# A change to a kernel

A Trainium2 kernel in Tile. Each change is traced through the code before it is run; then its result is given, and at the end why.

## The inputs

From the reference program:

~~~python
kernel_name = 'mk_decoder_preln_d1_seqx_r8_d90bc3'
~~~

The reference program's inputs, by name, type and shape:

~~~text
x: float32 [64, 64, 128]
ctx_1024: float32 [64, 64, 128]
L0_attn_W_DQ: float32 [128, 32]
L0_attn_b_DQ: float32 [32]
L0_attn_W_UQ: float32 [32, 1024]
L0_attn_b_UQ: float32 [1024]
L0_attn_W_DKV: float32 [128, 32]
L0_attn_b_DKV: float32 [32]
L0_attn_W_UK: float32 [32, 1024]
L0_attn_b_UK: float32 [1024]
L0_attn_W_UV: float32 [32, 1024]
L0_attn_b_UV: float32 [1024]
L0_attn_W_QR: float32 [32, 256]
L0_attn_b_QR: float32 [256]
L0_attn_W_KR: float32 [128, 32]
L0_attn_b_KR: float32 [32]
L0_attn_W_O: float32 [1024, 128]
L0_attn_b_O: float32 [128]
L0_xattn_Wg: float32 [128, 8]
L0_xattn_bg: float32 [8]
L0_xattn_W1: float32 [8, 128, 512]
L0_xattn_b1: float32 [8, 512]
L0_xattn_W2: float32 [8, 512, 128]
L0_xattn_b2: float32 [8, 128]
L0_ffn_gate_w: float32 [32, 128]
L0_ffn_gate_bias: float32 [32]
L0_ffn_w_gate: float32 [32, 64, 128]
L0_ffn_w_up: float32 [32, 64, 128]
L0_ffn_w_down: float32 [32, 128, 64]
L0_ffn_sh_gate: float32 [128, 128]
L0_ffn_sh_up: float32 [128, 128]
L0_ffn_sh_down: float32 [128, 128]
~~~

## The kernel

This version passes the check below. Parts that the changes do not touch are left out, as marked.

~~~python
import math
from contextlib import ExitStack
import concourse.bass as bass
import concourse.tile as tile
from concourse import mybir
from concourse.masks import make_identity
from concourse._compat import with_exitstack
F32 = mybir.dt.float32
F32R = mybir.dt.float32r
BF16 = mybir.dt.bfloat16
I32 = mybir.dt.int32
U32 = mybir.dt.uint32
DRAM = bass.MemoryType.DRAM
AF = mybir.ActivationFunctionType
ALU = mybir.AluOpType
AX = mybir.AxisListType
PSUM = bass.MemoryType.PSUM
P = 128
D = 128
B, S = 64, 64
TOK = B * S
TB = 512
NBLK = TOK // TB
NB = TB // S
NT = TB // P
NTT = TOK // P
H = 8
NQ = H // 2
DC = 32
DK = DC + 1
KA = DC + 2 * DK
HG = 3
NG = (H + HG - 1) // HG
EX = 8
TOPK = 2
XT = 512
XC = XT // P
NX = (TOPK * TOK + EX * (XT - 1)) // XT
FC = 4
ER = 32
NCH = ER // 2
GR = 8
EPS = 1e-5
NEVER = -3.0e38
@with_exitstack
def decoder_kernel(ctx: ExitStack, tc: tile.TileContext, a: dict, out: bass.AP):
    nc = tc.nc
    wp = ctx.enter_context(tc.tile_pool(name="weights", bufs=1))
    sm = ctx.enter_context(tc.tile_pool(name="small", bufs=1))
    dram = ctx.enter_context(tc.tile_pool(name="dram", bufs=1, space=DRAM))
    def load(pool, name, shape, src=None, eng=None):
        t = pool.tile(shape, F32, tag=name, name=name)
        (eng or nc.sync).dma_start(out=t, in_=a[name] if src is None else src)
        return t
    def in_tiles(ap, blk):
        return ap[blk * TB : (blk + 1) * TB, :].rearrange("(n p) d -> p n d", p=P)
    xs = wp.tile([P, NTT, D], F32, tag="xs", name="xs")
    def xblk(blk):
        return xs[:, blk * NT : (blk + 1) * NT, :]
    nc.sync.dma_start(out=xblk(0), in_=in_tiles(a["x"], 0))
    ident = wp.tile([P, P], F32, tag="ident", name="ident")
    make_identity(nc, ident)
    neg_half = wp.tile([P, NT], F32, tag="neg_half", name="neg_half")
    nc.gpsimd.memset(neg_half, -0.5)
    def per_row(ap, shape):
        return ap.unsqueeze(ap.ndim).to_broadcast(shape)
    def pair(pool, name, shape):
        return [pool.tile(shape, F32R, tag=name + x, name=name + x) for x in "hl"]
    def split(hi, lo, src, hi_eng=None, lo_eng=None):
        if hi_eng is nc.vector:
            nc.vector.tensor_copy(hi, src)
        else:
            nc.scalar.copy(hi, src)
        (lo_eng or nc.vector).tensor_tensor(lo, src, hi, ALU.subtract)
    def mm3(out, w, x, start, stop):
        nc.tensor.matmul(out, lhsT=w[0], rhs=x[0], start=start, stop=False)
        nc.tensor.matmul(out, lhsT=w[0], rhs=x[1], start=False, stop=False)
        nc.tensor.matmul(out, lhsT=w[1], rhs=x[0], start=False, stop=stop)
    def moments(x):
        nt = x.shape[1]
        stats = sm.tile([P, NT, 6], F32, tag="stats", name="stats", bufs=2)
        mv = sm.tile([P, NT, 2], F32, tag="mv", name="mv", bufs=3)
        for n in range(nt):
            nc.vector.bn_stats(stats[:, n, :], x[:, n, :])
            nc.vector.bn_aggr(mv[:, n, :], stats[:, n, :])
        ve = sm.tile([P, NT], F32, tag="ve", name="ve", bufs=2)
        nc.vector.tensor_scalar(ve[:, 0:nt], mv[:, 0:nt, 1], EPS, None, ALU.add)
        rstd = sm.tile([P, NT], F32, tag="rstd", name="rstd", bufs=3)
        nc.gpsimd.tensor_tensor(rstd[:, 0:nt], ve[:, 0:nt], neg_half[:, 0:nt], ALU.pow)
        return mv, rstd
    def scaled(x, mv, rstd, pool, tag, bufs):
        xn = pool.tile([P, x.shape[1], D], F32, tag=tag, name=tag, bufs=bufs)
        for n in range(x.shape[1]):
            nc.vector.tensor_scalar(xn[:, n, :], x[:, n, :], mv[:, n, 0:1], rstd[:, n : n + 1], ALU.subtract, ALU.mult)
        return xn
    def scaled_act(x, mv, rstd, pool, tag, bufs):
        n = x.shape[1]
        off = sm.tile([P, NT], F32, tag="off", name="off", bufs=2)
        nc.vector.scalar_tensor_tensor(off[:, 0:n], mv[:, 0:n, 0], -1.0, rstd[:, 0:n], ALU.mult, ALU.mult)
        xn = pool.tile([P, n, D], F32, tag=tag, name=tag, bufs=bufs)
        for i in range(n):
            nc.scalar.activation(
                xn[:, i, :], x[:, i, :], AF.Identity, bias=off[:, i : i + 1], scale=rstd[:, i : i + 1]
            )
        return xn
    def transposed(src, ps, tag, cols=NT):
        pt = ps.tile([D, cols * P], F32, tag=tag, name="pt")
        for n in range(cols):
            nc.tensor.transpose(pt[:, n * P : (n + 1) * P], src[:, n, :], ident)
        return pt
    def transposed_back(yT, ps, tag, cols=NT):
        pt = ps.tile([P, cols, D], F32, tag=tag, name="pt")
        for n in range(cols):
            nc.tensor.transpose(pt[:, n, :], yT[:, n * P : (n + 1) * P], ident)
        return pt
    def drain(g):
        for _ in g:
            pass
    def together(main, n_main, side, n_side):
        done = 0
        for i, _ in enumerate(main):
            while side is not None and done < (i + 1) * n_side / n_main:
                if next(side, "end") == "end":
                    side = None
                done += 1
        if side is not None:
            drain(side)
    slots = dram.tile([NX * XT, D], F32, tag="slots", name="slots")
    results = dram.tile([NX * XT, D], F32, tag="results", name="results")
    slot = [wp.tile([P, NTT], U32, tag=f"slot{k}", name=f"slot{k}") for k in range(TOPK)]
    weight = [wp.tile([P, NTT], F32, tag=f"weight{k}", name=f"weight{k}") for k in range(TOPK)]
    expert = wp.tile([P, NX], I32, tag="expert", name="expert")
    tri = wp.tile([P, EX * EX], F32, tag="tri", name="tri")
    ctx_a = ExitStack()
    wa = ctx_a.enter_context(tc.tile_pool(name="attn_w", bufs=1))
    aa = ctx_a.enter_context(tc.tile_pool(name="attn_a", bufs=2))
    ps = ctx_a.enter_context(tc.tile_pool(name="ps_attn", bufs=1, space=PSUM))
    rt = ctx_a.enter_context(tc.tile_pool(name="route", bufs=1))
    ctx_p = ExitStack()
    prep = ctx_p.enter_context(tc.tile_pool(name="prep", bufs=1))
# ... lines 141 to 147 left out
    m = prep.tile([P, H, KA], F32, tag="m_f", name="m_f")
# ... lines 149 to 161 left out
    vo = wa.tile([S + 1, NQ, D], F32, tag="vo", name="vo")
    b_k = wa.tile([HG * DK, NG], F32, tag="b_k", name="b_k")
    bs_k = prep.tile([KA, H], F32, tag="bs_k", name="bs_k")
    def context(blk):
        t = rt.tile([D, TB], F32, tag="ctx", name="ctx", bufs=3)
        nc.sync.dma_start(out=t, in_=a["ctxT"][:, blk * TB : (blk + 1) * TB])
        return t
# ... lines 169 to 172 left out
    def groups():
        return [(g, HG * g, min(HG, H - HG * g)) for g in range(NG)]
    UB = 2
    units = [[0], [1]] + [[b, b + 1] for b in range(2, NBLK, UB)]
    kz2 = [wa.tile([KA, H, UB * NB, S], F32R, tag="kz0", name="kz0")]
    cq2 = [wa.tile([KA, UB * NB, 2, S], F32R, tag=f"cq{k}", name=f"cq{k}") for k in range(2)]
    zb2 = [wa.tile([P, UB * NB, 2, DC], F32, tag=f"zb{k}", name=f"zb{k}") for k in range(2)]
    az3 = [wa.tile([S + 1, NQ, P], F32, tag=f"az{k}", name=f"az{k}") for k in range(3)]
    def blank(k, eng):
        eng.memset(cq2[k].bitcast(F32)[:, :, 1, :], 0.0)
        eng.memset(zb2[k], 0.0)
    def place(blk):
        return (0 if blk < 2 else blk // UB % 2), blk % UB * NB
    def seqs(blk):
        return slice(place(blk)[1], place(blk)[1] + NB)
    SL = 5
    agenda = {}
    def plan(at, fn, *args):
        agenda.setdefault(at, []).append((fn, args))
    def prepare_scores():
        for i in range(2):
            hs = slice(i * H // 2, (i + 1) * H // 2)
            pm = ps.tile([DC, H // 2, KA], F32, tag="a", name="pm", bufs=2)
# ... lines 196 to 200 left out
        pb = ps.tile([KA, H], F32, tag="e", name="pbs")
# ... lines 202 to 204 left out
    def prepare_packed():
        once = slice(DC, DC + DK)
        for t, ts in zip(m_hl, ms_hl):
            nc.gpsimd.tensor_copy(t, ts[:, :, once])
        pb = ps.tile([HG * DK, NG, HG], F32, tag="e", name="pb")
        for g, h, n in groups():
            nc.tensor.matmul(
                pb[0 : n * DK, g, 0:n], lhsT=w1q[:, h : h + n, :].rearrange("p h c -> p (h c)"),
                rhs=b_uk[:, h : h + n], start=True, stop=True,
            )
        for g, h, n in groups():
            t = prep.tile([HG * DK, HG], F32, tag="b_own", name="b_own", bufs=NG)
            nc.vector.tensor_tensor(t[0 : n * DK, 0:n], pb[0 : n * DK, g, 0:n], own[0 : n * DK, 0:n], ALU.mult)
            nc.vector.tensor_reduce(b_k[0 : n * DK, g : g + 1], t[0 : n * DK, 0:n], AX.X, ALU.add)
    def prepare_values():
        pv = ps.tile([S, NQ, D], F32, tag="a", name="pv", bufs=2)
        for q in range(NQ):
            for j in range(2):
                h = 2 * q + j
                nc.tensor.matmul(pv[:, q, :], lhsT=w_uv[:, h, :], rhs=w_o[:, h, :], start=j == 0, stop=j == 1)
        nc.scalar.copy(vo[0:S], pv)
    def prepare_offset():
        pb = ps.tile([1, D], F32, tag="e", name="pbx")
        for h in range(H):
            nc.tensor.matmul(pb, lhsT=b_uv[:, h : h + 1], rhs=w_o[:, h, :], start=h == 0, stop=False)
        for q in range(NQ):
            nc.tensor.matmul(pb, lhsT=b_v[0:S], rhs=vo[0:S, q, :], start=False, stop=q == NQ - 1)
        nc.vector.tensor_tensor(vo[S : S + 1, 0, :], pb, b_o, ALU.add)
    lns, xTs, zs, held = {}, {}, {}, {}
    def ln_moments(blk, part):
        if part == 0:
            lns[blk] = [
                sm.tile(s, F32, tag=n, name=n, bufs=3)
                for n, s in (("l_stats", [P, NT, 6]), ("l_mv", [P, NT, 2]), ("l_rstd", [P, NT]), ("l_off", [P, NT]))
            ]
        stats, mv, rstd, off = lns[blk]
        if part < 2:
            for n in range(2 * part, 2 * part + 2):
                nc.vector.bn_stats(stats[:, n, :], xblk(blk)[:, n, :])
        elif part == 2:
            for n in range(NT):
                nc.vector.bn_aggr(mv[:, n, :], stats[:, n, :])
            nc.vector.tensor_scalar(rstd, mv[:, :, 1], EPS, None, ALU.add)
            nc.gpsimd.tensor_tensor(rstd, rstd, neg_half, ALU.pow)
        else:
            nc.vector.scalar_tensor_tensor(off, mv[:, :, 0], -1.0, rstd, ALU.mult, ALU.mult)
    def ln_scale(blk, part):
        if part == 0:
            held["xn", blk] = aa.tile([P, NT, D], F32, tag="xn", name="xn", bufs=1)
        _, _, rstd, off = lns[blk]
        for n in range(2 * part, 2 * part + 2):
            nc.scalar.activation(
                held["xn", blk][:, n, :], xblk(blk)[:, n, :], AF.Identity, bias=off[:, n : n + 1],
                scale=rstd[:, n : n + 1],
            )
    def x_turned(blk, part):
        if part == 0:
            held["x", blk] = transposed_in(held.pop(("xn", blk)))
        elif part == 1:
            xTs[blk] = aa.tile([D, TB], F32, tag="xT", name="xT", bufs=2)
            nc.scalar.copy(xTs[blk], held.pop(("x", blk)))
    def transposed_in(xn):
        pt = ps.tile([D, TB], F32, tag="a", name="pt", bufs=2)
        for n in range(NT):
            nc.tensor.transpose(pt[:, n * P : (n + 1) * P], xn[:, n, :], ident)
        return pt
    def queries(blk, part):
        cq = cq2[place(blk)[0]][:, seqs(blk), 0, :]
        if part == 0:
            pq = held["q", blk] = ps.tile([KA, NB, S], F32, tag="a", name="pq", bufs=2)
            nc.tensor.matmul(pq.rearrange("p b t -> p (b t)"), lhsT=w_cq, rhs=xTs[blk], start=True, stop=True)
        elif part == 1:
            nc.scalar.activation(cq, held["q", blk], AF.Identity, bias=b_cq[0:KA])
        else:
            pq = held.pop(("q", blk))
            nc.vector.scalar_tensor_tensor(cq[0:DC], pq[0:DC], b_cq[0:DC], cq[0:DC], ALU.add, ALU.subtract)
    def latents(blk, part):
        unit = blk // UB if blk > 1 else -blk
        if part == 0:
            if unit not in zs:
                zs.clear()
                zs[unit] = aa.tile([P, UB, TB], F32R, tag="z", name="z", bufs=1)
            pz = held["z", blk] = ps.tile([P, TB], F32, tag="a", name="pz", bufs=2)
            nc.tensor.matmul(pz, lhsT=w_z, rhs=xTs[blk], start=True, stop=True)
        z = zs[unit][:, blk % UB]
        if part == 1:
            nc.scalar.activation(z, held["z", blk], AF.Identity, bias=b_z)
        elif part == 2:
            pz = held.pop(("z", blk))
            nc.vector.scalar_tensor_tensor(z[S:P], pz[S:P], b_z[S:P], z[S:P], ALU.add, ALU.subtract)
    def head_keys(h, part):
        kz = kz2[0][:, h, seqs(0), :]
        if part == 0:
            pk = held["k", h] = ps.tile([KA, NB, S], F32, tag="a", name="pks", bufs=2)
            o, z = pk.rearrange("p b t -> p (b t)"), zs[0]
            nc.tensor.matmul(o, lhsT=ms_hl[0][:, h, :], rhs=z[:, 0], start=True, stop=False)
            nc.tensor.matmul(o, lhsT=ms_hl[1][0:S, h, :], rhs=z[0:S, 0], start=False, stop=True)
        elif part == 1:
            nc.scalar.activation(kz, held["k", h], AF.Identity, bias=bs_k[:, h : h + 1])
        else:
            pk = held.pop(("k", h))
            r = slice(2 * DC, KA - 1)
            nc.vector.scalar_tensor_tensor(kz[r], pk[r], bs_k[r, h : h + 1], kz[r], ALU.add, ALU.subtract)
    def group_keys(u, g, i, part):
        h0, hn = HG * g, min(HG, H - HG * g)
        unit, rows, b = units[u], hn * DK, b_k[0 : hn * DK, g : g + 1]
        if part == 0:
            if i == 0:
                held["kk", u, g] = [
                    aa.tile([HG * DK, UB, TB], F32R, tag=f"kk{x}", name=f"kk{x}", bufs=2) for x in "hl"
                ]
            pk = held["pk", u, g, i] = ps.tile([HG * DK, TB], F32, tag="a", name="pk", bufs=2)
            w = [t[:, h0 : h0 + hn, :].rearrange("p h c -> p (h c)") for t in m_hl]
            z = zs[unit[0] // UB if unit[0] > 1 else -unit[0]][:, unit[i] % UB]
            nc.tensor.matmul(pk[0:rows], lhsT=w[0], rhs=z, start=True, stop=False)
            nc.tensor.matmul(pk[0:rows], lhsT=w[1][0:S], rhs=z[0:S], start=False, stop=True)
        elif part == 1:
            nc.scalar.activation(
                held["kk", u, g][0][0:rows, i], held["pk", u, g, i][0:rows], AF.Identity, bias=b
            )
        else:
            pk, kk = held.pop(("pk", u, g, i)), held["kk", u, g]
            nc.vector.scalar_tensor_tensor(kk[1][0:rows, i], pk[0:rows], b, kk[0][0:rows, i], ALU.add, ALU.subtract)
            if i == len(unit) - 1:
                n, kz = len(unit), kz2[place(unit[0])[0]]
                all_seqs = slice(seqs(unit[0]).start, seqs(unit[-1]).stop)
                d = [dram.tile([HG * DK, UB * TB], F32, tag=f"kd{x}", name=f"kd{x}", bufs=3) for x in "hl"]
                for x, t in zip(d, kk):
                    nc.sync.dma_start(
                        out=x[0:rows, 0 : n * TB], in_=t[0:rows, 0:n].rearrange("c i t -> c (i t)").bitcast(F32)
                    )
                for r0, width, x in ((0, DC, d[0]), (DC, DK, d[0]), (DC + DK, DK, d[1])):
                    nc.sync.dma_start(
                        out=kz[r0 : r0 + width, h0 : h0 + hn, all_seqs, :].rearrange("c h b t -> c h (b t)").bitcast(F32),
                        in_=x[0:rows, 0 : n * TB].rearrange("(h c) t -> c h t", c=DK)[0:width],
                    )
                held.pop(("kk", u, g))
    def block_values(blk, part):
        k, s0 = place(blk)
        if part == 0:
            pv = held["v", blk] = ps.tile([P, NT, DC], F32, tag="e", name="pv")
            for t in range(NT):
                nc.tensor.matmul(
                    pv[:, t, :], lhsT=xTs[blk][:, t * P : (t + 1) * P], rhs=w_z[:, 0:DC], start=True, stop=True
                )
        else:
            o = part - 1
            for j in range(2):
                nc.scalar.copy(
                    zb2[k][j * S : (j + 1) * S, s0 + o : s0 + NB : 2, j, :], held["v", blk][o * S : (o + 1) * S]
                )
    scale = 1.0 / math.sqrt(D + DC)
    prs, ats, atTs, pus, pos, pts = {}, {}, {}, {}, {}, {}
    def tile_place(t):
        k, s0 = place(t // NT)
        return k, s0 + t % NT * 2
    def scores(t):
        k, s0 = tile_place(t)
        prs[t] = ps.tile([P, H, S], F32, tag="b", name="pr", bufs=2)
        for i in range(2):
            nc.tensor.matmul(
                prs[t], lhsT=cq2[k].rearrange("p b k t -> p (b k t)")[:, (2 * s0 + i) * S : (2 * s0 + i + 2) * S],
                rhs=kz2[k][:, :, s0 + i, :], start=i == 0, stop=i == 1,
            )
    mxs, dens = {}, {}
    def largest(t):
        mxs[t] = sm.tile([P, H], F32, tag="amx", name="amx", bufs=2)
        nc.vector.tensor_reduce(mxs[t], prs[t], AX.X, ALU.max)
    def relative(t):
        shape = [P, H, S]
        ats[t] = aa.tile(shape, F32, tag="at", name="at", bufs=4)
        nc.vector.tensor_tensor(ats[t], prs.pop(t), per_row(mxs.pop(t), shape), ALU.subtract)
    def exponent(t):
        nc.scalar.activation(ats[t], ats[t], AF.Exp, scale=scale)
    def total(t):
        dens[t] = sm.tile([P, H], F32, tag="aden", name="aden", bufs=2)
        nc.vector.tensor_reduce(dens[t], ats[t], AX.X, ALU.add)
    def divided(t):
        nc.vector.reciprocal(dens[t], dens[t])
        nc.gpsimd.tensor_tensor(ats[t], ats[t], per_row(dens.pop(t), [P, H, S]), ALU.mult)
    def turned(t):
        pts[t] = ps.tile([P, NQ, P], F32, tag="c", name="pt_at")
        at = ats.pop(t)
        for q in range(NQ):
            nc.tensor.transpose(pts[t][:, q, :], at[:, 2 * q : 2 * q + 2, :].rearrange("p h t -> p (h t)"), ident)
    def turned_copy(t):
        atTs[t] = aa.tile([P, NQ, P], F32, tag="atT", name="atT")
        nc.scalar.copy(atTs[t], pts.pop(t))
    def values(t):
        k, s0 = tile_place(t)
        pu = pus[t] = ps.tile([S, NQ, P], F32, tag="u", name="pu")
        atT = atTs.pop(t)
        for i in range(2):
            r = slice(i * S, (i + 1) * S)
            nc.tensor.matmul(
                pu[:, :, r], lhsT=zb2[k][:, s0 + i].rearrange("p j c -> p (j c)"), rhs=atT[:, :, r],
                start=True, stop=True,
            )
    def values_copy(t):
        nc.scalar.copy(az3[t % 3][0:S], pus.pop(t))
    def added(t):
        az = az3[t % 3]
        pos[t] = ps.tile([P, D], F32, tag="d", name="po")
        for q in range(NQ):
            r = slice(0, S + 1 if q == 0 else S)
            nc.tensor.matmul(pos[t], lhsT=az[r, q, :], rhs=vo[r, q, :], start=q == 0, stop=q == NQ - 1)
    def summed(t):
        nc.vector.tensor_tensor(xs[:, t, :], pos.pop(t), xs[:, t, :], ALU.add)
    two, rows, todo, sent = {}, {}, [], []
    def two_group(t):
        return (t, 1) if t >= NTT - NT else (t // NT * NT, NT)
    def two_stats(t):
        g, n = two_group(t)
        if g == t:
            two[g] = [
                sm.tile(s, F32, tag=k, name=k, bufs=4)
                for k, s in (("t_mv", [P, NT, 2]), ("t_rstd", [P, NT]), ("t_off", [P, NT]))
            ]
            rows[g] = aa.tile([P, n, D], F32, tag=f"xo{n}", name="xo", bufs=4)
        stats = sm.tile([P, 6], F32, tag="t_stats", name="t_stats", bufs=2)
        nc.vector.bn_stats(stats, xs[:, t, :])
        nc.vector.bn_aggr(two[g][0][:, t - g, :], stats)
    def two_scale(g, n, part):
# ... lines 428 to 431 left out
        elif part == 1:
            nc.vector.scalar_tensor_tensor(off[:, 0:n], mv[:, 0:n, 0], -1.0, rstd[:, 0:n], ALU.mult, ALU.mult)
        else:
            i = part - 2
            nc.scalar.activation(
# ... lines 437 to 439 left out
    def send(g, i):
        for k in range(TOPK):
            d = nc.gpsimd.indirect_dma_start(
                out=slots[:, :], out_offset=bass.IndirectOffsetOnAxis(ap=slot[k][:, g + i : g + i + 1], axis=0),
                in_=rows[g][:, i, :], in_offset=None,
            )
            for j in sent:
                tc.declare_no_dep(d.ins, j.ins, reason="every slot is written once")
            sent.append(d)
    shape8 = [P, NTT, EX]
    def rt_tile(name, shape, dtype=F32):
        return rt.tile(shape, dtype, tag=name, name=name)
    lg, top, idx = rt_tile("lg", shape8), rt_tile("top8", shape8), rt_tile("idx8", shape8, U32)
    count, ones_b, tri_b = rt_tile("count", [P, 32]), rt_tile("ones_b", [P, P], BF16), rt_tile("tri_b", [P, P], BF16)
    zero = rt_tile("zero", [P, D])
    def routing_constants():
        nc.gpsimd.memset(ones_b, 1.0)
        nc.gpsimd.memset(tri_b, 1.0)
        nc.gpsimd.affine_select(
            out=tri_b, in_=tri_b, compare_op=ALU.is_gt, fill=0.0, base=0, pattern=[[1, P]], channel_multiplier=-1
        )
        nc.gpsimd.iota(count, [[1, 32]], channel_multiplier=0, allow_small_or_imprecise_dtypes=True)
        nc.gpsimd.memset(zero, 0.0)
    def logits(blk):
        pl = ps.tile([P, NT, EX], F32, tag="e", name="pl")
        cx = ctxs.pop(blk)
        for n in range(NT):
            nc.tensor.matmul(pl[:, n, :], lhsT=cx[:, n * P : (n + 1) * P], rhs=wg, start=True, stop=True)
        if blk + 3 < NBLK:
            ctxs[blk + 3] = context(blk + 3)
        s = slice(blk * NT, (blk + 1) * NT)
        nc.vector.tensor_tensor(lg[:, s], pl, bg.unsqueeze(1).to_broadcast([P, NT, EX]), ALU.add)
    def best(blk):
        for n in range(blk * NT, (blk + 1) * NT):
            nc.vector.max(top[:, n, :], lg[:, n, :])
        for n in range(blk * NT, (blk + 1) * NT):
            nc.vector.max_index(idx[:, n, :], top[:, n, :], lg[:, n, :])
    def routing():
        ex = rt_tile("ex", [P, NTT])
        nc.vector.tensor_tensor(ex, top[:, :, 1], top[:, :, 0], ALU.subtract)
        best2 = rt_tile("best2", [P, TOPK, NTT])
        for k in range(TOPK):
            nc.vector.tensor_copy(best2[:, k, :], idx[:, :, k])
        yield
        nc.scalar.activation(ex, ex, AF.Exp)
        one = [rt_tile(f"one{k}", shape8) for k in range(TOPK)]
        numbers = count[:, 0:EX].unsqueeze(1).to_broadcast(shape8)
        for k in range(TOPK):
            nc.vector.tensor_tensor(one[k], numbers, per_row(best2[:, k, :], shape8), ALU.is_equal)
        mask = rt_tile("mask", shape8, BF16)
        nc.vector.tensor_tensor(mask, one[0], one[1], ALU.add)
        yield
        pp = ps.tile(shape8, F32, tag="a", name="pp", bufs=2)
        nc.tensor.matmul(
            pp.rearrange("p n e -> p (n e)"), lhsT=tri_b, rhs=mask.rearrange("p n e -> p (n e)"),
            start=True, stop=False,
        )
        for s in range(1, NTT):
            nc.tensor.matmul(
                pp[:, s:].rearrange("p n e -> p (n e)"), lhsT=ones_b,
                rhs=mask[:, 0 : NTT - s].rearrange("p n e -> p (n e)"), start=False, stop=s == NTT - 1,
            )
        mine = rt_tile("mine", [P, EX])
        nc.vector.tensor_reduce(mine, mask.rearrange("p n e -> p e n"), AX.X, ALU.add)
        mine_b = rt_tile("mine_b", [P, EX], BF16)
        nc.vector.tensor_copy(mine_b, mine)
        pos = rt_tile("pos", shape8)
        nc.vector.tensor_copy(pos, pp)
        yield
        pn = ps.tile([P, EX], F32, tag="e", name="pn")
# ... lines 510 to 517 left out
        tiles = rt_tile("tiles", [P, EX])
# ... lines 519 to 529 left out
        nc.vector.tensor_scalar(base, base, float(XT), None, ALU.mult)
        nc.vector.tensor_tensor(pos, pos, base.unsqueeze(1).to_broadcast(shape8), ALU.add)
        yield
        for k in range(TOPK):
# ... lines 534 to 545 left out
    def blank_slots(i):
        nc.sync.dma_start(
            out=slots[i * XT : (i + 1) * XT, :].rearrange("(p r) d -> p r d", p=P),
            in_=zero.unsqueeze(1).to_broadcast([P, XC, D]),
        )
    MANUAL = {mybir.EngineType.PE, mybir.EngineType.DVE, mybir.EngineType.Activation}
    manual = tc.manual_schedule(engines=MANUAL)
    manual.__enter__()
    idle = wp.tile([P, TB], BF16, tag="idle", name="idle")
    nc.vector.memset(idle, 0.0)
    warm = ps.tile([P, TB], F32, tag="b", name="warm", bufs=2)
    for i in range(12):
        nc.tensor.matmul(warm, lhsT=idle[:, 0:P], rhs=idle, start=True, stop=True)
    tiny = sm.tile([P, 1], F32, tag="tiny", name="tiny")
    nc.scalar.activation(tiny, neg_half[:, 0:1], AF.Exp)
    blank(0, nc.vector)
    for i in range(3):
        ln_moments(0, i)
    blank(1, nc.gpsimd)
    for k in range(3):
        nc.gpsimd.memset(az3[k][S : S + 1, 0, :], 1.0)
    routing_constants()
    prepare_scores()
    ln_moments(0, 3)
    for i in range(2):
        ln_scale(0, i)
    for i in range(2):
        x_turned(0, i)
    split(*ms_hl, m, hi_eng=nc.vector)
    for part in range(3):
        latents(0, part)
    for part in range(3):
        queries(0, part)
    w1q = prep.tile([P, H, DK], F32, tag="w1q", name="w1q")
    nc.gpsimd.tensor_copy(w1q, w_uq[:, :, DC : DC + DK])
    for i in range(H + 2):
        for part in (2, 1, 0):
            if 0 <= i - part < H:
                head_keys(i - part, part)
    for i in range(3):
        block_values(0, i)
    scores(0)
    prepare_packed()
    ln_moments(1, 0)
    ln_moments(1, 1)
    ln_moments(1, 2)
    prepare_values()
    ln_moments(1, 3)
    prepare_offset()
    ln_scale(1, 0)
    ln_scale(1, 1)
    def job(at, fn, *args):
        plan(at, fn, *args, 0)
        plan(at + 1, fn, *args, 1)
        plan(at + 3, fn, *args, 2)
    def plan_ln(at, blk):
        for i in range(4):
            plan(at + (0, 1, 2, 4)[i], ln_moments, blk, i)
        for i in range(2):
            plan(at + 6 + i, ln_scale, blk, i)
    def plan_values(at, blk):
        for i in range(3):
            plan(at + i, block_values, blk, i)
    def plan_unit(u, at):
        unit = units[u]
        for g in range(NG):
            for i in range(len(unit)):
                job(at, group_keys, u, g, i)
                at += STEP
        for b in unit:
            job(at, queries, b)
            plan_values(at + 1, b)
            at += STEP
        return at
    def plan_start(at, unit):
        for i, b in enumerate(unit):
            plan_ln(at - 9 + 4 * i, b)
        for fn in (x_turned, latents):
            for b in unit:
                job(at, fn, b)
                at += STEP
        return at
    STEP = 2
    job(0, x_turned, 1)
    job(2, latents, 1)
    at = plan_unit(1, 4)
    for i, b in enumerate(units[2]):
        plan_ln(at - 9 + 4 * i, b)
    plan(at - 2, lambda: nc.sync.dma_start(out=xs[:, 4 * NT :, :], in_=a["x"][4 * TB :, :].rearrange("(n p) d -> p n d", p=P)))
    for fn in (x_turned, latents):
        for b in units[2]:
            job(at, fn, b)
            at += STEP
    for u in range(2, len(units)):
        at = max(at, units[u - 1][0] * NT * SL + 1)
        at = plan_unit(u, at)
        if u + 1 < len(units):
            at = max(at + 2, units[u - 1][0] * NT * SL + 20)
            at = plan_start(at, units[u + 1])
    def route():
        for b in range(NBLK):
            logits(b)
            yield
            best(b)
            yield
        yield from routing()
    for i in range(NX):
        plan(2 + i // 2, blank_slots, i)
    routes = route()
    routed = False
    def each(fn, t):
        if 0 <= t < NTT:
            fn(t)
    def now(at):
        nonlocal routed
        for fn, args in agenda.pop(at, ()):
            fn(*args)
        if not routed and at >= ROUTE:
            routed = next(routes, "end") == "end"
    ROUTE = 3
    SENDS = 2
    t = 0
    while t < NTT + 5 or agenda:
        assert not agenda or min(agenda) >= SL * t, min(agenda)
        if t == 3:
            ctx_p.close()
            stg = ctx_a.enter_context(tc.tile_pool(name="staged", bufs=1))
            kz2.append(stg.tile([KA, H, UB * NB, S], F32R, tag="kz1", name="kz1"))
        each(values, t - 3)
        each(scores, t + 1)
        each(largest, t)
        now(SL * t)
        each(values_copy, t - 3)
        each(relative, t)
        each(turned, t - 2)
        now(SL * t + 1)
        each(exponent, t)
        each(turned_copy, t - 2)
        each(summed, t - 5)
        each(total, t - 1)
        now(SL * t + 2)
        each(divided, t - 1)
        each(added, t - 4)
        each(two_stats, t - 5)
        now(SL * t + 3)
        if 0 <= t - 5 < NTT:
            g, n = two_group(t - 5)
            if t - 5 == g + n - 1:
                for i, at in enumerate((4, 7, *range(8, 8 + n))):
                    plan(SL * t + at, two_scale, g, n, i)
        now(SL * t + 4)
        if routed:
            for _ in range(SENDS):
                if todo:
                    send(*todo.pop(0))
        t += 1
    manual.__exit__(None, None, None)
# ... lines 703 to 705 left out
    wf = ctx.enter_context(tc.tile_pool(name="ffn_w", bufs=1))
# ... lines 707 to 711 left out
    xa = ctx_x.enter_context(tc.tile_pool(name="expert_a", bufs=2))
    ps = ctx_x.enter_context(tc.tile_pool(name="ps_expert", bufs=2, space=PSUM))
    def ffn_weights():
        def one(pr, at, src):
            st = xa.tile([P, 512], F32, tag="st", name="st")
            if src.ndim == 2:
                v = st[:, 0 : src.shape[-1]]
            else:
                v = st[:, 0 : src.shape[-1] * src.shape[-2]].rearrange("p (c d) -> p c d", d=src.shape[-1])
            nc.sync.dma_start(out=v, in_=src)
            split(at(pr[0]), at(pr[1]), v)
        one(gate_w, lambda t: t, a["gate_w"])
        yield
        for k in [NCH, *range(0, NCH, 4)]:
            s = slice(k, k + (1 if k == NCH else 4))
            for pr, n in ((f_gate, "f_gate"), (f_up, "f_up"), (f_down, "f_down")):
                one(pr, lambda t: t[:, s, :], a[n][:, s, :])
                yield
    def fetch(i):
        e = nc.sync.value_load(expert[0:1, i : i + 1], min_val=0, max_val=EX - 1)
        st = xa.tile([P, 2, FC * P], F32, tag="ws", name="ws")
# ... lines 733 to 737 left out
        w = xa.tile([P, 2, 2, FC * P], F32R, tag="w", name="w", bufs=3)
        split(w[:, 0], w[:, 1], st, hi_eng=nc.vector, lo_eng=nc.gpsimd)
        b = xa.tile([P, FC + 1], F32, tag="b", name="b", bufs=3)
        nc.sync.dma_start(out=b, in_=a["b12"][bass.ds(e, 1)].rearrange("o p k -> (o p) k"))
        x = xa.tile([P, XC, D], F32, tag="x", name="x", bufs=3)
        nc.sync.dma_start(out=x, in_=slots[i * XT : (i + 1) * XT, :].rearrange("(p c) d -> p c d", c=XC))
        return w, b, x
    def expert_tiles():
        fetched = {i: fetch(i) for i in range(2)}
        xTs = {}
        def turn(i):
            pt = transposed(fetched[i][2], ps, "t", XC)
            xTs[i] = [xa.tile([D, XT], F32R, tag=f"xT{k}", name=f"xT{k}") for k in "hl"]
            split(*xTs[i], pt)
        turn(0)
        hs, pys = {}, {}
        def finish(i):
            yT = xa.tile([D, XT], F32, tag="yT", name="yT")
            nc.scalar.activation(yT, pys.pop(i), AF.Identity, bias=fetched[i][1][:, FC : FC + 1])
            return yT
        def store(i, yT):
            pt = transposed_back(yT, ps, "t", XC)
            y = xa.tile([P, XC, D], F32, tag="y", name="y")
            nc.scalar.copy(y, pt)
            nc.sync.dma_start(out=results[i * XT : (i + 1) * XT, :].rearrange("(p c) d -> p c d", c=XC), in_=y)
        def up(i, f):
            w, b, _ = fetched[i]
            ph = ps.tile([P, XT], F32, tag="ph", name="ph", bufs=3)
            s = slice(f * P, (f + 1) * P)
            mm3(ph, (w[:, 0, 0, s], w[:, 1, 0, s]), xTs[i], True, True)
            h = xa.tile([P, XT], F32, tag="h", name="h", bufs=3)
            nc.scalar.activation(h, ph, AF.Relu, bias=b[:, f : f + 1])
            hs[i, f] = [xa.tile([P, XT], F32R, tag=f"h{k}", name=f"h{k}", bufs=4) for k in "hl"]
            split(*hs[i, f], h, hi_eng=nc.vector if f % 2 else None)
        def down(i, f):
            if f == 0:
                pys[i] = ps.tile([D, XT], F32, tag="py", name="py")
            w = fetched[i][0]
            s = slice(f * P, (f + 1) * P)
            mm3(pys[i], (w[:, 0, 1, s], w[:, 1, 1, s]), hs.pop((i, f)), f == 0, f == FC - 1)
        steps = [(i, f) for i in range(NX) for f in range(FC)]
        lag = 2
        y = {}
        for k in range(len(steps) + lag + 3):
            if k < len(steps):
                i, f = steps[k]
                if f == 0 and i + 2 < NX:
                    fetched[i + 2] = fetch(i + 2)
                up(i, f)
                if f == 1 and i + 1 < NX:
                    turn(i + 1)
            if 0 <= k - lag < len(steps):
                i, f = steps[k - lag]
                down(i, f)
                if f == FC - 1:
                    y[i] = finish(i)
            if k - lag - 2 >= 0 and (k - lag - 2) % FC == FC - 1 and (k - lag - 2) // FC < NX:
                i = (k - lag - 2) // FC
                store(i, y.pop(i))
                fetched.pop(i)
            yield
    together(expert_tiles(), NX * FC, ffn_weights(), 18)
    ctx_x.close()
    fa = ctx.enter_context(tc.tile_pool(name="ffn_a", bufs=2))
    ps = ctx.enter_context(tc.tile_pool(name="ps_ffn", bufs=1, space=PSUM))
    gathered = {}
    def gather(blk, n, k):
        if n == 0 and k == 0:
            gathered[blk] = [fa.tile([P, NT, D], F32, tag=f"g{k}", name=f"g{k}") for k in range(TOPK)]
        t = blk * NT + n
        nc.gpsimd.indirect_dma_start(
            out=gathered[blk][k][:, n, :], out_offset=None, in_=results[:, :],
            in_offset=bass.IndirectOffsetOnAxis(ap=slot[k][:, t : t + 1], axis=0),
        )
    CH = NCH + 1
    def chunk(q):
        blk, k = divmod(q, CH)
        return blk, (k if blk == NBLK - 1 else (k - 1) % CH)
    xTs, pts, cds, cs, pgu, gus, hs, accs = {}, {}, {}, {}, {}, {}, {}, {}
    def routed_weights(xT):
        shape = [P, NT, ER]
        def tiny(name, shape):
            return sm.tile(shape, F32, tag=name, name=name)
        pl = ps.tile(shape, F32, tag="t", name="pl")
# ... lines 822 to 824 left out
        yield
        scores = tiny("scores", shape)
        nc.scalar.activation(scores, pl, AF.Sigmoid)
        yield
        sc = tiny("sc", shape)
        nc.vector.tensor_tensor(sc, scores, gate_b.unsqueeze(1).to_broadcast(shape), ALU.add)
        yield
        g4 = sc.rearrange("p n (g k) -> p (n g) k", k=4)
# ... lines 833 to 837 left out
        best = tiny("best", [P, NT, GR])
        nc.vector.tensor_reduce(best.rearrange("p n g -> p (n g)"), pairs, AX.X, ALU.max)
        yield
        top4 = tiny("top4", [P, NT, GR])
        for n in range(NT):
            nc.vector.max(top4[:, n, :], best[:, n, :])
        yield
        nc.vector.memset(top4[:, :, 4:GR], NEVER)
# ... lines 846 to 862 left out
        for n in range(NT):
            nc.vector.max(top[:, n, :], masked[:, n, :])
        yield
        for n in range(NT):
# ... lines 867 to 870 left out
        yield
        nc.vector.tensor_tensor(c, c, scores, ALU.mult)
        yield
        den = tiny("den", [P, NT])
# ... lines 875 to 883 left out
        pt = ps.tile([ER, TB], F32, tag="t", name="pt")
# ... lines 885 to 887 left out
        cT = fa.tile([ER, TB], F32, tag="c32T", name="c32T")
        nc.scalar.copy(cT, pt)
        d = dram.tile([ER, TB], F32, tag="c32d", name="c32d", bufs=2)
        nc.sync.dma_start(out=d, in_=cT)
        yield d
    def warm_up(n):
        t = ps.tile([P, TB], F32, tag="ps", name="warm", bufs=6)
        for _ in range(n):
            nc.tensor.matmul(t, lhsT=idle[:, 0:P], rhs=idle, start=True, stop=True)
    WARM = (5, 5, 5, 2)
    def normal(blk, n):
# ... lines 899 to 905 left out
        stats = sm.tile([P, 6], F32, tag="fstats", name="fstats", bufs=2)
        nc.vector.bn_stats(stats, x)
        yield
        mv = sm.tile([P, 2], F32, tag="fmv", name="fmv", bufs=3)
        nc.vector.bn_aggr(mv, stats)
        yield
        rstd = sm.tile([P, 1], F32, tag="frstd", name="frstd", bufs=3)
# ... lines 913 to 916 left out
        off = sm.tile([P, 1], F32, tag="foff", name="foff", bufs=2)
# ... lines 918 to 920 left out
        xn = fa.tile([P, D], F32, tag="xn", name="xn")
        nc.scalar.activation(xn, x, AF.Identity, bias=off, scale=rstd)
        for _ in range(Y[2]):
            yield
        if n == 0:
            xTs[blk] = [fa.tile([D, TB], F32R, tag=f"xT{k}", name=f"xT{k}", bufs=3) for k in "hl"]
            pts[blk] = ps.tile([D, TB], F32, tag="t", name="pt")
        s = slice(n * P, (n + 1) * P)
        pt = pts[blk][:, s]
        nc.tensor.transpose(pt, xn, ident)
        if blk == 0:
            warm_up(WARM[n])
        for _ in range(Y[3]):
            yield
        nc.scalar.copy(xTs[blk][0][:, s], pt)
        for _ in range(Y[4]):
            yield
        nc.vector.tensor_tensor(xTs[blk][1][:, s], pt, xTs[blk][0][:, s], ALU.subtract)
        yield
    APART = 3
    Y = (2, 2, 2, 2, 2)
    PARTS = 5 + sum(Y) + (NT - 1) * APART
    def start(blk):
        tiles = []
        for i in range(PARTS):
            if i % APART == 0 and i // APART < NT:
                tiles.append(normal(blk, i // APART))
            for g in list(tiles):
                if next(g, "end") == "end":
                    tiles.remove(g)
            yield
        for cds[blk] in routed_weights(xTs[blk]):
            yield
    def up(q):
        blk, k = chunk(q)
        pgu[q] = [ps.tile([P, TB], F32, tag="ps", name=n, bufs=6) for n in ("pg", "pu")]
        for p, w in zip(pgu[q], (f_gate, f_up)):
            mm3(p, (w[0][:, k, :], w[1][:, k, :]), xTs[blk], True, True)
    def gate(q):
        gus[q] = fa.tile([P, TB], F32, tag="g", name="g", bufs=GB)
        nc.scalar.activation(gus[q], pgu[q][0], AF.Silu)
    def gated(q):
        nc.vector.tensor_tensor(gus[q], gus[q], pgu.pop(q)[1], ALU.mult)
    def combine(blk, i):
        cs[blk, i] = fa.tile([P, 2, TB], F32, tag="c", name="c", bufs=3)
        rows = cds[blk].rearrange("(k j) t -> j k t", j=2)
        for j in range(2):
            nc.sync.dma_start(
                out=cs[blk, i][j * 64 : (j + 1) * 64], in_=rows[j, 2 * i : 2 * i + 2, :].partition_broadcast(64)
            )
    def weighted(q):
        blk, k = chunk(q)
        if k < NCH:
            nc.gpsimd.tensor_tensor(gus[q], gus[q], cs[blk, k // 2][:, k % 2, :], ALU.mult)
    def high(q):
        hs[q] = [fa.tile([P, TB], F32R, tag=f"h{i}", name=f"h{i}", bufs=8) for i in "hl"]
        nc.scalar.copy(hs[q][0], gus[q])
    def low(q):
        nc.vector.tensor_tensor(hs[q][1], gus.pop(q), hs[q][0], ALU.subtract)
    def down(q):
        blk, k = chunk(q)
        if q % CH == 0:
            accs[blk] = ps.tile([D, TB], F32, tag="acc", name="acc")
        mm3(accs[blk], (f_down[0][:, k, :], f_down[1][:, k, :]), hs.pop(q), q % CH == 0, q % CH == CH - 1)
    def end(blk):
        yT = fa.tile([D, TB], F32, tag="yT", name="yT", bufs=1)
        acc = accs.pop(blk)
        x, to = xblk(blk), in_tiles(out, blk)
        halves = 2 if blk == NBLK - 1 else 1
        width = NT // halves
        for i in range(halves):
# ... lines 992 to 995 left out
        pt = ps.tile([P, NT, D], F32, tag="t", name="pt")
# ... lines 997 to 1003 left out
    FAST = 9
    HOLD, RATE, START1, GB, OFF, ENDS = 7, 0.6, 4, 13, 4, 3
    def weigh_at(q):
        if 0 < q < CH:
            return max(q + 1, HOLD + int((q - 1) * RATE))
        return q + 1
    ctx.enter_context(tc.manual_schedule(engines={
# ... lines 1011 to 1025 left out
    NQC = NBLK * CH
    at = {}
    for q in range(NQC):
        w = weigh_at(q)
        for i, part in enumerate((weighted, high, low, down)):
            at.setdefault(w + (0, 2, 2, 4)[i], {}).setdefault(part, []).append(q)
        if chunk(q)[1] % 2 == 0 and chunk(q)[1] < NCH:
            c = w - 5 if q >= CH else max(w - 5, HOLD - 1)
            if q >= 7:
                c = max(c, weigh_at(q - 5))
            at.setdefault(c, {}).setdefault(combine, []).append(q)
    starts, ends = [first], []
    def parts():
        for g in list(starts):
            for _ in range(2 if s < FAST else 1):
                if g in starts and next(g, "end") == "end":
                    starts.remove(g)
    for s in range(NQC + 8):
        now = at.get(s, {})
        for b in range(1, NBLK):
            if s == (START1 if b == 1 else (b - 1) * CH - OFF):
                starts.append(start(b))
        for q in now.get(high, ()):
# ... lines 1049 to 1057 left out
        b, i = s // CH + 2, s % CH - 2
        if b < NBLK and 0 <= i < NT * TOPK:
            gather(b, i // TOPK, i % TOPK)
        if s < NQC:
# ... lines 1062 to 1077 left out
def laid_out(i):
# ... lines 1079 to 1081 left out
    def c(v):
        return np.ascontiguousarray(v)
    at, xa, ff = "L0_attn_", "L0_xattn_", "L0_ffn_"
    stack = [*range(DC), *range(DK), *range(DK)]
    def heads(w, b, width):
        return np.concatenate([w, b[None]], 0).reshape(DK, H, width).transpose(2, 1, 0)[:, :, stack]
    def flat(v):
        return v.reshape(P, -1)
    def column(v):
        return np.concatenate([v, np.zeros(P - len(v), f)])[:, None]
    def per_head(w):
        return w.reshape(DC, H, D).transpose(2, 1, 0)
# ... lines 1094 to 1098 left out
    b_dq, one = g[at + "b_DQ"], np.ones(1, f)
    def columns(routed, shared):
        m = np.concatenate([routed.reshape(ER * 64, D), shared], 0)
        return c(m.reshape(NCH + 1, P, D).transpose(2, 0, 1))
    down = np.concatenate(
# ... lines 1104 to 1134 left out
def kernel(**inputs):
# ... lines 1136 to 1139 left out
    for name, v in laid_out(inputs).items():
        arrays[f"in_{name}"] = v
        aps[name] = nc.dram_tensor(f"in_{name}", v.shape, mybir.dt.from_np(v.dtype), kind="ExternalInput").ap()
    out = nc.dram_tensor("out_x", (TOK, D), F32, kind="ExternalOutput").ap()
# ... lines 1144 to 1148 left out
~~~

## The check

Each version is built for the chip and then run in the instruction-level simulator with its race detector on. The run must end, and the outputs must be finite and agree with the reference within bounds. A version can fail by a data race, a semaphore race, a deadlock, NaN or inf, wrong values, a read of memory that it has not written, or a refusal by the build. The simulator fills memory that was never written with NaN and refuses most reads of bytes that still belong to an earlier tile. Tile gives a tile its slot at its first write; tiles of one tag take their slots in the order in which the code first writes them, while other ready work may be reordered; a deadlock over slots is found when the kernel is built.

## Change 1, to the kernel above

~~~diff
--- before.py
+++ after.py
@@ -230,7 +230,7 @@
         for q in range(NQ):
             nc.tensor.matmul(pb, lhsT=b_v[0:S], rhs=vo[0:S, q, :], start=False, stop=q == NQ - 1)
         nc.vector.tensor_tensor(vo[S : S + 1, 0, :], pb, b_o, ALU.add)
-    lns, xTs, zs, held = {}, {}, {}, {}
+    lns, xTs, zs, held, done = {}, {}, {}, {}, {('k', 0)}
     def ln_moments(blk, part):
         if part == 0:
             lns[blk] = [
@@ -250,7 +250,7 @@
             nc.vector.scalar_tensor_tensor(off, mv[:, :, 0], -1.0, rstd, ALU.mult, ALU.mult)
     def ln_scale(blk, part):
         if part == 0:
-            held["xn", blk] = aa.tile([P, NT, D], F32, tag="xn", name="xn", bufs=1)
+            held["xn", blk] = aa.tile([P, NT, D], F32, tag="xn", name="xn", bufs=2)
         _, _, rstd, off = lns[blk]
         for n in range(2 * part, 2 * part + 2):
             nc.scalar.activation(
@@ -277,6 +277,7 @@
             nc.scalar.activation(cq, held["q", blk], AF.Identity, bias=b_cq[0:KA])
         else:
             pq = held.pop(("q", blk))
+            done.add(('q', blk))
             nc.vector.scalar_tensor_tensor(cq[0:DC], pq[0:DC], b_cq[0:DC], cq[0:DC], ALU.add, ALU.subtract)
     def latents(blk, part):
         unit = blk // UB if blk > 1 else -blk
@@ -339,6 +340,8 @@
                         in_=x[0:rows, 0 : n * TB].rearrange("(h c) t -> c h t", c=DK)[0:width],
                     )
                 held.pop(("kk", u, g))
+                if g == NG - 1:
+                    done.update(('k', b) for b in unit)
     def block_values(blk, part):
         k, s0 = place(blk)
         if part == 0:
@@ -349,6 +352,8 @@
                 )
         else:
             o = part - 1
+            if o:
+                done.add(('v', blk))
             for j in range(2):
                 nc.scalar.copy(
                     zb2[k][j * S : (j + 1) * S, s0 + o : s0 + NB : 2, j, :], held["v", blk][o * S : (o + 1) * S]
@@ -360,6 +365,7 @@
         return k, s0 + t % NT * 2
     def scores(t):
         k, s0 = tile_place(t)
+        assert {('q', t // NT), ('k', t // NT)} <= done, (t, done)
         prs[t] = ps.tile([P, H, S], F32, tag="b", name="pr", bufs=2)
         for i in range(2):
             nc.tensor.matmul(
@@ -392,6 +398,7 @@
         nc.scalar.copy(atTs[t], pts.pop(t))
     def values(t):
         k, s0 = tile_place(t)
+        assert ('v', t // NT) in done, t
         pu = pus[t] = ps.tile([S, NQ, P], F32, tag="u", name="pu")
         atT = atTs.pop(t)
         for i in range(2):
@@ -578,22 +585,23 @@
         queries(0, part)
     w1q = prep.tile([P, H, DK], F32, tag="w1q", name="w1q")
     nc.gpsimd.tensor_copy(w1q, w_uq[:, :, DC : DC + DK])
-    for i in range(H + 2):
+    jobs = [(head_keys, h) for h in range(H)] + [(x_turned, 1), (latents, 1), (queries, 1)]
+    for i in range(len(jobs) + 2):
         for part in (2, 1, 0):
-            if 0 <= i - part < H:
-                head_keys(i - part, part)
+            if 0 <= i - part < len(jobs):
+                fn, x = jobs[i - part]
+                fn(x, part)
+        if i < 4:
+            ln_moments(1, i)
+        if 4 <= i < 6:
+            ln_scale(1, i - 4)
+        if i == H + 1:
+            scores(0)
     for i in range(3):
         block_values(0, i)
-    scores(0)
     prepare_packed()
-    ln_moments(1, 0)
-    ln_moments(1, 1)
-    ln_moments(1, 2)
     prepare_values()
-    ln_moments(1, 3)
     prepare_offset()
-    ln_scale(1, 0)
-    ln_scale(1, 1)
     def job(at, fn, *args):
         plan(at, fn, *args, 0)
         plan(at + 1, fn, *args, 1)
@@ -613,9 +621,12 @@
                 job(at, group_keys, u, g, i)
                 at += STEP
         for b in unit:
-            job(at, queries, b)
-            plan_values(at + 1, b)
-            at += STEP
+            if b == 1:
+                plan_values(at, b)
+            else:
+                job(at, queries, b)
+                plan_values(at + 1, b)
+                at += STEP
         return at
     def plan_start(at, unit):
         for i, b in enumerate(unit):
@@ -626,18 +637,16 @@
                 at += STEP
         return at
     STEP = 2
-    job(0, x_turned, 1)
-    job(2, latents, 1)
-    at = plan_unit(1, 4)
+    at = max(plan_unit(1, 0), 8)
     for i, b in enumerate(units[2]):
-        plan_ln(at - 9 + 4 * i, b)
+        plan_ln(2 * i, b)
     plan(at - 2, lambda: nc.sync.dma_start(out=xs[:, 4 * NT :, :], in_=a["x"][4 * TB :, :].rearrange("(n p) d -> p n d", p=P)))
     for fn in (x_turned, latents):
         for b in units[2]:
             job(at, fn, b)
             at += STEP
     for u in range(2, len(units)):
-        at = max(at, units[u - 1][0] * NT * SL + 1)
+        at = max(at + 1, units[u - 1][0] * NT * SL + 1 if u > 2 else 0)
         at = plan_unit(u, at)
         if u + 1 < len(units):
             at = max(at + 2, units[u - 1][0] * NT * SL + 20)
~~~

### Trace

1. The diff, hunk by hunk.
 - `done = {('k', 0)}` and the `done.add` and `assert` lines are Python only. They touch no buffer, but an assert could stop the build.
 - Tag `xn` goes from bufs=1 to 2. Each tile is 4·128·4 = 2048 B, so this adds 2 KiB per partition.
 - The prelude pipeline now runs 8 head_keys jobs, then x_turned, latents and queries of block 1. ln_moments and ln_scale of block 1 are interleaved, and `scores(0)` comes at i=9. Tags touched include `a`, `b`, `z`, `xT`, `xn`, and `cq2[0]`.
 - `plan_unit` skips queries for b=1 and plans only its values.
 - The start times change: unit 1 from 0, layer norm of blocks 2 and 3 at 0 and 2, and unit u at `at + 1` with the floor dropped for u=2. Tags include `a`, `e`, `kk`, `kz1`.

2. Prelude by hand. jobs has 11 entries and i runs 0..12.
 - At i=0, head_keys(0,0) is the only one of the jobs that runs.
 - `ln_moments(1, i)` runs at i=0..3 and ln_scale at 4 and 5, so `held["xn",1]` exists before x_turned(1,0) at i=8.
 - At i=9: head_keys(7,2), x_turned(1,1), latents(1,0), then scores(0). Part 1 precedes part 0 inside the step, so xTs[1] is assigned before latents reads it.
 - All eight heads of kz are written by then, and queries(0,2) has added ('q',0), so the assert holds.
 - At i=12, queries(1,2) ends the pipeline.

3. Does latents(1,0) clear z too early? `zs.clear()` runs at i=9, and the last `zs[0]` use is head_keys(7,0) at i=7. The new z is first written by ACT at i=10 and waits for PE reads already queued. Unit key -1 and index `[:, 1]` match group_keys' `-unit[0]` and `unit[i] % UB`. This closes.

4. Does queries(1) overwrite what scores(0) reads? `place(1)` is (0, 8), so sequences 8..15 of cq2[0] are written. Block 0 uses 0..7. Disjoint.

5. Tag `a` in the prelude, bufs=2. At step i, job i-2 gives its slot up in part 2 before job i's part 0. x_turned gives its slot up in part 1. At most two tiles are live, so there is no circular wait.

6. Agenda times by hand.
 - `plan_unit(1, 0)`: group_keys at 0, 2, 4; values at 6, 7, 8; returns 6, and `at` becomes 8.
 - plan_ln(0,2): scale at 6 and 7. plan_ln(2,3): scale at 8 and 9.
 - x_turned(2) at 8, x_turned(3) at 10, latents(2) at 12, latents(3) at 14, leaving at=16.
 - u=2: `max(16 + 1, 0)` = 17. Jobs start at 17, 19, 21, 23, 25, 27; each has parts at s, s+1, s+3. Then queries at 29 and 31, leaving 33.

7. Does ln_scale(3,0) at 8 collide with xn of block 2, unread until x_turned(2,0) later in slot 8? The second xn buffer, last used by block 1, takes it. Closed by `bufs=2`.

8. Is kz2[1] present? It is appended when t==3, before now(15). The first use is group_keys(2,0,1,2) at 22. The minimum-key assert in the loop also holds.

9. The new asserts.
 - scores(4) comes in iteration 3; ('k',1) is added at slot 7 and ('q',1) in the prelude.
 - values(4) comes in iteration 7; ('v',1) is added at 7.
 - scores(8) comes in iteration 7, before now(35); the last key job ends at 30 and queries(2) at 32.
 - u=3 starts at 49, with keys done at 62 and scores(16) before now(75).
 - u=4 starts at 81, with keys done at 94 and scores(24) before now(115). All hold.

10. Overwrites across units. u=3 writes kz2[0] from 54, after scores(7) in iteration 6. Its zb2[0] writes come from 63, after values(7) in iteration 10. xTs[3] at 11 replaces xTs[1], last read at 6. In order.

11. Tag `e` (one buffer) with the moved values of block 1. pv is written at 6 and read by ACT at 7 and 8. logits(2) in slot 7 writes pl after the slot-8 copy frees pv. That copy is the next ACT operation and needs only pv, so the wait resolves.

12. Tag `a` is also used by `pp` in routing. In which slot? `ROUTE = 3`, and one `next(routes)` runs per slot. logits(b) is at 3+2b and best(b) at 4+2b, so best(7) is at 18. Routing's first piece is at 19, its second at 20, its third at 21. The third piece holds the `pp` matmuls and `nc.vector.tensor_copy(pos, pp)` before its yield.

13. Who holds `a` at slot 21? `now` runs the agenda before the route.
 - Job 17 (unit 2, g0, i0): part 2 at 20, released.
 - Job 19 (g0, i1): part 0 at 19, ACT part 1 at 20, DVE part 2 `scalar_tensor_tensor(kk[1]..., pk...)` at 22. Still live.
 - Job 21 (g1, i0): part 0 at 21 writes its pk in the slot left by job 17; its part 2 is at 24. Live.
 pp is the third tile with two slots. Its first write must wait for job 19's release.

14. Can job 19's last reader run? It is on DVE in slot 22. `MANUAL` contains PE, DVE and Activation, so code order governs those engines. Ahead of it on DVE stands `tensor_copy(pos, pp)` from slot 21, which needs pp's matmuls on PE. Those matmuls need job 19's slot. The circle is: pp matmul → release of pk(19) → DVE slot 22 → pos copy → pp matmul.

15. Is this new? In the old schedule unit 1 began at 4, giving `at` 10 after the keys and 12 after queries. Starts ran at 12, 14, 16, 18, leaving at=20, and u=2 began at max(20, 21) = 21. At slot 21 latents(3), started at 18, ran its part 2 before pp. Only job 21 was live, and pp had a slot. The later pk at 23 took pp's slot, freed by the pos copy. The new start of 17 puts key jobs on odd slots around 21, so two are live there.

16. Does space fail first? The growth is 2 KiB in `aa`, and a full total cannot be formed with the weight declarations left out. The unseen part of routing comes after the pp step and two_scale is not on this circle, so neither changes the finding.

17. Weighing. Data orders, asserts and overwrites close. The circle over the two `a` slots in slot 21 rests on printed lines and fixed code order, hence holds on every schedule. It should be met while the kernel is built, before any value is computed. The forecast is a deadlock.

Verdict before the run: it deadlocks (chance of passing: 5 in 100).

### Result

The version deadlocked.

~~~text
DeadlockException: Deadlock detected!
Tile pp_736 (needed by I-737, InstMatmult from kernel.py::500) is waiting for a slot of tag 'a' of pool 'ps_attn' (bufs=2); all of that tag's slots are held by pk_698, pk_733.
If the tiles on a line above must be live at the same time, raise bufs= for their tag or give some of them another tag.
  line 1153, in kernel: with tile.TileContext(nc, schedule_with_timeline_sim=True) as tc:
~~~

## Trying a fix

Steps 12 to 14 found it: pp_736, whose matmul I-737 at line 500 waits, is the slot-21 routing tile; pk_698 and pk_733 are the jobs of 19 and 21. The added `at + 1` gives the odd start; starting at 16 frees one slot by 21.

~~~diff
--- before.py
+++ after.py
@@ -647,5 +647,5 @@
             at += STEP
     for u in range(2, len(units)):
-        at = max(at + 1, units[u - 1][0] * NT * SL + 1 if u > 2 else 0)
+        at = max(at, units[u - 1][0] * NT * SL + 1 if u > 2 else 0)
         at = plan_unit(u, at)
         if u + 1 < len(units):
~~~

Key jobs now start at 16, 18, 20. At 21, job 18's last reader precedes `pp` on DVE, so only job 20 holds a slot; the pos copy frees the other before 22. Latents(3) ends at 17, before its keys at 18. Unit 3 starts at 48 and unit 4 at 81, as before the change. Remaining risks: the extra 2 KiB for `xn`, and faults past slot 21 hidden by the deadlock. Chance of passing: 87 in 100.

The patched version passed the check.

The pass confirms that the deadlock is gone and that the extra 2 KiB for `xn` fits; nothing was run on a chip. The patch cures the fault for the check. It gives up the added slot of delay: unit 2 starts at 16, unit 3 at 48. `pp` still shares tag `a`, so changing `ROUTE` or moving these jobs to odd slots needs a recount.

## Why change 1 failed

The deciding rule is that a tile waiting for a slot cannot be served by a release that stands, in fixed code order on DVE, behind an instruction needing that tile. It comes from `MANUAL` and `bufs=2`; the message names the waiting tile, its tag and the two holders, and the order on DVE is read from the code. Before the change, unit 2 began on the very slot that `pp` uses, after the latents had been released, so one `pk` was live there.

On a chip. The build stops while the instructions are being ordered, so no program exists and nothing reaches a chip.

The trace in hindsight. The forecast was right, and steps 12 to 14 decided it. Step 15's account of the earlier schedule also recounts. One detail of step 9 is false: ('v',1) is added at slot 8, not 7, because `if o:` is true only in part 2 of `block_values`, planned at 8. The assert still holds, since values(4) comes in iteration 7, and the forecast does not rest on it. The asserts of step 9 were met, since the error is raised at the `with tile.TileContext` line, where scheduling follows the whole trace of the kernel. The failing run does not test step 10 on overwrites or any computed value; the pass of the patched version is the evidence there, though it starts units 2 and 3 one slot earlier. Step 16 left the space total open; the patched version keeps `bufs=2` for `xn` and builds. The deadlock finding rested on no left-out line.

To carry over. When a change shifts the start of software-pipelined jobs in a hand-ordered schedule, recount, at each slot where unrelated work borrows the same tag, how many tiles are live and whether their releasing instruction stands behind an instruction that needs the borrowed tile on a fixed-order engine.
